# A change to a kernel

A Trainium2 kernel in raw Bass. Each change is traced through the code before it is run; then its result is given, and at the end why.

## The inputs

From the reference program:

~~~python
kernel_name = 'mk_xattn_seq_d2_seqx_r4_ddf4c1'
~~~

The reference program's inputs, by name, type and shape:

~~~text
x: float32 [4, 512, 256]
ctx_768: float32 [4, 1601, 192]
L0_xattn_Wq1: float32 [256, 1024]
L0_xattn_Wk1: float32 [256, 1024]
L0_xattn_Wv1: float32 [256, 1024]
L0_xattn_Wo1: float32 [1024, 256]
L0_xattn_bo1: float32 [256]
L0_xattn_Wq2: float32 [256, 1024]
L0_xattn_Wk2: float32 [192, 1024]
L0_xattn_Wv2: float32 [192, 1024]
L0_xattn_Wo2: float32 [1024, 256]
L0_xattn_bo2: float32 [256]
L0_xattn_Wp: float32 [256, 2048]
L0_xattn_bp: float32 [2048]
L0_xattn_Wf: float32 [1024, 256]
L0_xattn_bf: float32 [256]
L0_xattn_g1: float32 [256]
L0_xattn_b1: float32 [256]
L0_xattn_g2: float32 [256]
L0_xattn_b2: float32 [256]
L0_xattn_g3: float32 [256]
L0_xattn_b3: float32 [256]
L1_xattn_sq_w: float32 [256, 256]
L1_xattn_sk_w: float32 [256, 256]
L1_xattn_sv_w: float32 [256, 256]
L1_xattn_so_w: float32 [256, 256]
L1_xattn_so_b: float32 [256]
L1_xattn_cq_w: float32 [256, 256]
L1_xattn_ck_w: float32 [192, 256]
L1_xattn_cv_w: float32 [192, 256]
L1_xattn_co_w: float32 [256, 256]
L1_xattn_co_b: float32 [256]
L1_xattn_n1_g: float32 [256]
L1_xattn_n1_b: float32 [256]
L1_xattn_n2_g: float32 [256]
L1_xattn_n2_b: float32 [256]
L1_xattn_n3_g: float32 [256]
L1_xattn_n3_b: float32 [256]
L1_xattn_n4_g: float32 [256]
L1_xattn_n4_b: float32 [256]
L1_xattn_f1_w1: float32 [256, 1024]
L1_xattn_f1_b1: float32 [1024]
L1_xattn_f1_w2: float32 [1024, 256]
L1_xattn_f1_b2: float32 [256]
L1_xattn_f2_w1: float32 [256, 1024]
L1_xattn_f2_b1: float32 [1024]
L1_xattn_f2_w2: float32 [1024, 256]
L1_xattn_f2_b2: float32 [256]
~~~

## The kernel

This version passes the check below. Parts that the changes do not touch are left out, as marked.

~~~python
import math
from contextlib import ExitStack, suppress
from typing import Callable, NamedTuple
import concourse.bass as bass
from concourse import mybir
F32 = mybir.dt.float32
F32R = mybir.dt.float32r
ALU = mybir.AluOpType
ACT = mybir.ActivationFunctionType
AX = mybir.AxisListType
P = 128
B = 4
NQ = 512
DIM = 256
KT = DIM // P
CTX = 192
CROWS = 2 * P
CREST = CTX - P
SC = 1601
SCP = SC + 1
HEADS = 16
FF = 1024
FT = FF // P
W1_ = "L1_xattn_"
SBUF_ROOM = 205 * 1024
EPS = 1e-5
BANK = 512
class Attention:
    def __init__(self, name, layer, keys, cross):
        self.name, self.layer, self.keys, self.cross = name, layer, keys, cross
# ... lines 31 to 34 left out
        self.groups_b = HEADS // self.G
        self.NG = B * self.groups_b
# ... lines 37 to 40 left out
        self.scale = self.dh ** -0.5
# ... lines 42 to 44 left out
        self.rows = self.inner // self.groups_b
# ... lines 46 to 48 left out
        return [c for c in (2 * cp, 2 * cp + 1) if c < self.NC]
SELF0 = Attention("self0", 0, NQ, False)
# ... lines 51 to 61 stand in the diff
           ("L1_xattn_n1_g", 2), ("L1_xattn_n1_b", 2), ("L1_xattn_n2_g", 2), ("L1_xattn_n2_b", 2),
# ... lines 63 to 69 left out
def words(ap):
    return ap.bitcast(F32) if ap.dtype == F32R else ap
class Program:
    def __init__(self, nc, ins, out, keep):
        self.nc, self.ins, self.out, self.keep = nc, ins, out, keep
        self.phase_sems, self.old_sems, self.handles, self.old_handles = ExitStack(), ExitStack(), [], []
        self.done_sems, self.done_handles = ExitStack(), []
        def dram(name, shape, dt):
            return nc.dram_tensor(name, shape, dt, kind="Internal").ap()
# ... lines 79 to 93 left out
    def sbuf(self, name, shape, dt):
        return self.keep.enter_context(self.nc.sbuf_tensor(name, shape, dt))
    def sem(self, name):
        handle = self.phase_sems.enter_context(self.nc.semaphore(name))
        self.handles.append(handle)
        return handle
# ... lines 100 to 112 left out
    def clear(self, pool, handles):
        numbers = sorted(handle.num for handle in handles)
        first = 0
        for n in range(1, len(numbers) + 1):
            if n == len(numbers) or numbers[n] != numbers[n - 1] + 1:
                pool.sem_clear(range(numbers[first], numbers[n - 1] + 1))
                first = n
# ... lines 120 to 122 left out
def setup_phase(pr):
# ... lines 124 to 126 left out
    with ExitStack() as st:
        block = st.enter_context(nc.Block())
# ... lines 129 to 144 left out
def wide_projection(pr, name, attn, x_in, after=None, x_out=None, fill=False):
# ... lines 146 to 148 left out
    cross = a.cross
    ko = after[0].groups_b if after else 0
# ... lines 151 to 154 left out
    LAST = B - 1
    NX = 1 if after else 2
# ... lines 157 to 159 left out
    OP = 2
# ... lines 161 to 163 left out
    kvs = sorted(ks + vs, key=lambda step: (step[1] + 0.5) / len(ks if step[0] == "k" else vs))
# ... lines 165 to 167 left out
    def of(b, steps):
        return [(kind, m, b) for kind, m in steps] if 0 <= b < B else []
    front = [("after", 0), ("after", 1), ("residual", 0)]
    mean, var_, scale, shift = ([(kind, 0)] for kind in ("mean", "var", "scale", "shift"))
    context = [("context", 0), ("context", 1)]
    def sem(what):
        return pr.sem(f"{name}_{what}")
    w_raw = [sem(f"w_raw{s}") for s in range(8)]
    w_hi, w_split = sem("w_hi"), sem("w_split")
    x_loaded, x_stored, x_summed = ([sem(f"{what}{n}") for n in range(NX)] for what in
                                    ("x_loaded", "x_stored", "x_summed"))
    o_first, o_loaded = [sem(f"o_first{n}") for n in range(ko // OP)], sem("o_loaded")
    ctx_loaded, ctx_hi_done, ctx_split = sem("ctx_loaded"), sem("ctx_hi_done"), sem("ctx_split")
    d_tile, d_read, a_tile, a_read = sem("d_tile"), sem("d_read"), sem("a_tile"), sem("a_read")
# ... lines 182 to 188 left out
    with ExitStack() as st:
        def sb(what, shape, dt=F32):
            return st.enter_context(nc.sbuf_tensor(f"{name}_{what}", shape, dt))
        weights = []
        def weight(which, p, t, n):
            pair = [sb(f"{which}_{h}", [p, t, n], F32R) for h in ("hi", "lo")]
# ... lines 195 to 200 left out
        if after:
            wo = weight(after[1], P, ko, DIM)
            wq = weight(attn[3], P, KT, a.inner)
        x = [sb(f"x{n}", [P, KT, NQ]) for n in range(NX)]
        xc, sq = sb("xc", [P, KT, NQ]), sb("sq", [P, KT, NQ])
        ud = sq
        var = sb("var", [P, NQ])
        with nc.sbuf_tensor(f"{name}_k_raw", [P, 2, 1024], F32) as k_raw:
            pass
        sp_hi, sp_lo = sb("split_hi", [P, SPL, NQ], F32R), sb("split_lo", [P, SPL, NQ], F32R)
        with nc.sbuf_tensor(f"{name}_qv_raw", [P, 2 * NZ, 1024], F32) as qv_raw:
            pass
        z = [[sb(f"z{n}_{h}", [P, KT, NQ], F32R) for h in ("hi", "lo")] for n in range(NZ)]
        v_sb = sb("v_sb", [P, VPL, a.inner])
        if after:
            x_from = sb("x_from", [P, KT, NQ])
            o = [sb(f"o_{h}", [P, ko, NQ], F32R) for h in ("hi", "lo")]
        if cross:
            ctx_raw = sb("ctx_raw", [P, 2, SCP])
            c = [sb(f"c_{h}", [P, 2, SCP], F32R) for h in ("hi", "lo")]
# ... lines 221 to 226 left out
        pieces, split_by = [], {}
        for which, hi, lo, p, t, n in weights:
# ... lines 229 to 235 left out
        def split(first, last):
            return [("piece", i, 0) for i in range(split_by[first] if first else 0, split_by[last])]
        if after:
            parts = [[("load_o", n)] for n in range(ko // OP)]
            first = ks[:6] + [s for s in kvs if s not in ks[:6]]
# ... lines 241 to 272 left out
        block = st.enter_context(nc.Block())
        def product3(out, w, wsl, y, ysl, kts):
            n = 0
            for kt in range(kts):
                for wi, yi in ((0, 0), (0, 1), (1, 0)):
                    last = nc.tensor.matmul(out, w[wi][(slice(None), kt) + wsl], y[yi][(slice(None), kt) + ysl],
                                            start=(n == 0), stop=(n == 3 * kts - 1))
                    n += 1
            return last
# ... lines 282 to 291 left out
            def load_x(b):
                dst = x_from if after else x[b % NX]
                sp.dma_start(dst[:], x_in[b]).then_inc(x_loaded[b % NX], 16)
            def load_o(b):
                for h in range(2):
                    sp.dma_start(words(o[h][:]), pr.o[after[0].name][h][b * ko:(b + 1) * ko]
                                 .rearrange("g p n -> p g n")).then_inc(o_loaded, 16)
            def load_context(b):
                sp.dma_start(ctx_raw[:], pr.ins["ctx"][b]).then_inc(ctx_loaded, 16)
            def load_pieces(first, last):
                for _, i, _ in split(first, last):
                    sp.dma_start(pieces[i][3], pieces[i][0]).then_inc(w_raw[i], 16)
# ... lines 304 to 375 left out
        def _(pe):
            def free_d(step):
                if d_no[step] >= ND:
                    pe.wait_ge(d_read, d_no[step] - ND + 1)
                return d_bank(step)
# ... lines 381 to 384 left out
            for step in steps:
                kind, m, b = step
                if kind == "after" and b == 0:
                    if m:
                        continue
                    outs = [free_d(("after", t, b)) for t in range(KT)]
# ... lines 391 to 492 left out
        def _(dve):
            for step in steps:
# ... lines 495 to 498 left out
                if kind == "piece":
                    dve.wait_ge(w_hi, m + 1)
                    hi, lo, raw, stacked = pieces[m][1:]
# ... lines 502 to 511 left out
                        dve.wait_ge(d_tile, d_no["after", t, b] + 1)
                        nc.vector.scalar_tensor_tensor(out=xb[:, t, :], in0=d_bank(("after", t, b)),
                                                       scalar=pr.vcol(after[2], t), in1=x_from[:, t, :],
                                                       op0=ALU.add, op1=ALU.add).then_inc(x_summed[0], 1)
# ... lines 516 to 549 left out
                elif kind == "context":
                    dve.wait_ge(ctx_hi_done, KT * b + m + 1)
                    nc.vector.tensor_tensor(c[1][:, m], ctx_raw[:, m], c[0][:, m].bitcast(F32), ALU.subtract)\
                        .then_inc(ctx_split, 1)
                elif kind in ("q", "k"):
                    n, w = split_no[step], NQ if kind == "q" else k_place(m)[2]
                    dve.wait_ge(hi_done, n + 1)
# ... lines 557 to 571 stand in the diff
    slots = 3 if a.cross else 4
    shapes = {"k_stack": [P, 2, a.kp], "q_stack": [P, 2, NQ], "v": [P, a.NC, P]}
    return [n % slots for n in range(a.NG - slots, a.NG)], shapes
def narrow_regions(a):
    order, shapes = narrow_slots(a)
    slot = sum(tile_bytes(shape) for shape in shapes.values())
    dead = (len(order) - 1) * slot
    late = dead + slot + tile_bytes([P, 4, 4, BANK])
# ... lines 580 to 583 left out
def feed_phase(pr, name, after, ff, attn=None, x_in=None, x_out=None, before=None):
# ... lines 585 to 588 left out
    cross = a is not None and a.cross
    ko = after[0].groups_b
# ... lines 591 to 594 left out
    LAST = B - 1
# ... lines 596 to 601 left out
    def front(b):
        return [("after", 0, b), ("after", 1, b), ("residual", 0, b)] if b < B else []
    def norm(ln, b, part):
        return [(part, ln, b)] if 0 <= b < B else []
    def of(b, steps):
        return [(kind, m, b) for kind, m in steps] if 0 <= b < B else []
    def gates(b, m0, m1):
        return of(b, [("gate", m) for m in range(m0, m1)])
    kvs = sorted(ks + vs, key=lambda step: (step[1] + 0.5) / len(ks if step[0] == "k" else vs))
    outs = [("gate_end", 0), ("out", 0), ("out", 1), ("store_x", 0)]
# ... lines 612 to 624 left out
    def window_cross(b):
        held, now = (b, B) if b == LAST else (B, b if b else B)
        return (gates(b + 1, 0, 1) + norm(1, b, "mean") + of(b if b else B, [("context", 0)]) + gates(b + 1, 1, 2)
# ... lines 628 to 632 left out
                + of(b + 1, outs[1:2]) + norm(0, b + 2, "shift") + of(b + 1, outs[2:]))
    def takes_d(kind):
        return kind in ("after", "mean", "var", "q", "k", "out") or (kind == "gate" and geglu)
    def takes_a(kind):
        return kind in ("gate", "v")
    ND, NA = 4, 4
# ... lines 639 to 652 stand in the diff
    x_summed, centred = sem("x_summed"), sem("centred")
    squared, inverted, rooted, scaled = sem("squared"), sem("inverted"), sem("rooted"), sem("scaled")
    z_hi_done, z_done = sem("z_hi_done"), sem("z_done")
    u_hi, u_lo, hi_done = sem("u_hi"), sem("u_lo"), sem("hi_done")
# ... lines 657 to 659 left out
    with ExitStack() as st:
        room_at, room_ends = narrow_regions(before) if before else ({}, {})
        region_of = {what: region for region, tiles in FEED_PLACES.get(name, {}).items() for what in tiles}
        def put(what, shape, dt, at):
            with ExitStack() as below:
                if at:
                    below.enter_context(nc.sbuf_tensor(f"{name}_below_{what}", [P, at // 4], F32))
                return below.enter_context(nc.sbuf_tensor(f"{name}_{what}", shape, dt))
        def sb(what, shape, dt=F32):
            if not before:
                return st.enter_context(nc.sbuf_tensor(f"{name}_{what}", shape, dt))
            region = region_of.get(what, "top")
            at = room_at[region]
            room_at[region] += tile_bytes(shape)
            assert room_at[region] <= room_ends[region], (name, what, region)
            starts[what] = at
            return put(what, shape, dt, at)
# ... lines 677 to 679 left out
            pair = [sb(f"{which}_{h}", [p, t, n], F32R) for h in ("hi", "lo")]
            weights.append((which, pair[0], pair[1], p, t, n))
            return pair
        wo = weight(after[1], P, ko, DIM)
# ... lines 684 to 687 left out
        w2 = weight(ff[5], P, FT, DIM)
        if attn:
            wq = weight(attn[3], P, KT, a.inner)
# ... lines 691 to 696 stand in the diff
        ud = sq
# ... lines 698 to 710 stand in the diff
            sp_hi, sp_lo = sb("split_hi", [P, SPL, NQ], F32R), sb("split_lo", [P, SPL, NQ], F32R)
            v_sb = sb("v_sb", [P, VPL, a.groups_b * P])
            if cross:
                if not before:
                    with nc.sbuf_tensor(f"{name}_ctx_raw", [P, 2, SCP], F32) as ctx_raw:
                        pass
                c = [sb(f"c_{h}", [P, 2, SCP], F32R) for h in ("lo", "hi")][::-1]
                if before:
                    ctx_raw = put("ctx_raw", [P, 2, SCP], F32, starts["c_lo"])
# ... lines 720 to 724 left out
        pieces, split_by = [], {}
        for which, hi, lo, p, t, n in weights:
# ... lines 727 to 729 left out
            for t0 in range(0, t, step):
                for n0 in range(0, n, 1024):
                    t1, n1 = min(t, t0 + step), min(n, n0 + 1024)
                    stacked = for_context and t0 == 1
# ... lines 734 to 750 stand in the diff
            for b in range(B):
                steps += window_cross(b)
        elif attn:
            steps += norm(0, 0, "mean") + split(w_o, w_1) + norm(0, 0, "var") + split(w_1, w_last)
            steps += norm(0, 0, "scale") + norm(0, 0, "shift") + gates(0, 0, 4) + front(1) + gates(0, 4, 5)
            steps += norm(0, 1, "mean") + gates(0, 5, 7) + norm(0, 1, "var") + gates(0, 7, FT) + of(0, outs[:1])
            steps += norm(0, 1, "scale") + of(0, outs[1:2]) + norm(0, 1, "shift") + of(0, outs[2:])
# ... lines 758 to 766 stand in the diff
        d_no = {step: n for n, step in enumerate(s for s in steps if takes_d(s[0]))}
        a_no = {step: n for n, step in enumerate(s for s in steps if takes_a(s[0]))}
        split_no = {step: n for n, step in enumerate(s for s in steps if s[0] in "qk")}
        v_no = {step: n for n, step in enumerate(s for s in steps if s[0] == "v")}
        ln_no = {step[1:]: n for n, step in enumerate(s for s in steps if s[0] == "mean")}
# ... lines 772 to 776 left out
            return ps[:, ND + a_no[step] % NA, :]
# ... lines 778 to 797 stand in the diff
        def rest_of_piece(dve, m):
            dve.wait_ge(w_hi, m + 1)
            hi, lo, stacked = pieces[m][1], pieces[m][2], pieces[m][6]
            if stacked:
                nc.vector.tensor_tensor(hi[CREST:P], raw_piece(m)[CREST:P], hi[CREST:P].bitcast(F32),
# ... lines 803 to 812 stand in the diff
            for kt in range(kts):
                for wi, yi in ((0, 0), (0, 1), (1, 0)):
                    last = nc.tensor.matmul(out, w[wi][(slice(None), kt) + wsl], y[yi][(slice(None), kt) + ysl],
                                            start=(n == 0), stop=(n == 3 * kts - 1))
                    n += 1
            return last
        def product5(out, x_, xsl, y, ysl):
            pairs = [(x_[0][:, 0], y[0][:, 0]), (x_[0][:, 0], y[1][:, 0]), (x_[1][:, 0], y[0][:, 0]),
                     (x_[0][:, 1], y[0][:, 1])]
            rest = (x_[0], y[1]) if x_ is not c else (x_[1], y[0])
            pairs.append(tuple(t[:, 1] for t in rest))
            for n, (p_, r_) in enumerate(pairs):
                last = nc.tensor.matmul(out, p_[:, xsl], r_[:, ysl], start=(n == 0), stop=(n == 4))
            return last
        @block.sync
# ... lines 828 to 837 stand in the diff
                n, b = split_no[step], step[2]
                sp.wait_ge(d_read, d_no[step] + 1)
                for part, src in zip(scr, (sp_hi, sp_lo)):
                    flat = part.rearrange("(b g) r s -> b (g r) s", b=B)
                    sp.dma_start(flat[b, m * P:(m + 1) * P, c0:c0 + w], words(src[:, n % SPL, 0:w]))\
                        .then_inc(split_stored[n % SPL], 16)
            def load_pieces(first, last):
                for _, i, _ in split(first, last):
                    if i >= NR:
# ... lines 847 to 863 stand in the diff
                elif kind == "load_context":
                    sp.wait_ge(d_tile, ctx_last[b - 1] + 1)
                    sp.wait_ge(a_tile, v_last[b - 1] + 1)
                    load_context(b)
                elif kind == "store_x":
                    for t in ([slice(0, KT)] if b < LAST else [slice(t, t + 1) for t in range(KT)]):
                        sp.wait_ge(d_read, d_no["out", t.stop - 1, b] + 1)
                        sp.dma_start(x_out[b][:, t], x[b % 2][:, t]).then_inc(x_stored, 16)
# ... lines 872 to 886 left out
        @block.gpsimd
        def _(pool):
            if not before:
                pr.clear_old(pool)
            if attn:
                pad = v_sb[:].rearrange("p s (h m) -> p (s h) m", m=32)
                nc.gpsimd.memset(pad[:, :, 16:32], 0.0).then_inc(pad_done, 1)
                pool.wait_ge(pad_done, 1)
                nc.gpsimd.memset(pad[:, :, 16:17], 1.0).then_inc(pad_done, 1)
            if before:
                pool.wait_ge(x_stored, 16)
                pr.clear(pool, pr.done_handles)
        @block.tensor
        def _(pe):
            def free_d(step):
                if d_no[step] >= ND:
                    pe.wait_ge(d_read, d_no[step] - ND + 1)
                return d_bank(step)
            def free_a(step):
                if a_no[step] >= NA:
                    pe.wait_ge(a_read, a_no[step] - NA + 1)
                elif end and a_no[step] == NA - 1:
                    pe.wait_ge(*end.out_copied)
# ... lines 910 to 914 left out
            for step in steps:
                kind, m, b = step
                if kind == "after" and b == 0:
                    if m:
                        continue
                    pe.wait_ge(w_split, split_by[w_o])
                    if end:
                        pe.wait_ge(*end.maxima_read)
                    for kt in range(ko):
                        if kt % OP == 0:
                            pe.wait_ge(o_first[kt // OP], 32)
# ... lines 926 to 939 stand in the diff
                    else:
                        pe.wait_ge(x_summed, KT * (b + 1))
                    statistic(free_d(step), x[b % 2])
                elif kind == "var":
                    pe.wait_ge(squared, 2 * ln_no[m, b] + 2)
                    statistic(free_d(step), sq)
                elif kind == "gate":
                    if m == 0:
                        pe.wait_ge(w_split, split_by[w_1])
# ... lines 949 to 991 left out
        def _(act):
            def u_round(b, m):
                if m == 0 and b == 0:
                    act.wait_ge(w_split, len(pieces))
                if geglu:
                    act.wait_ge(d_read, d_no["gate", m, b] + 1)
                else:
                    act.wait_ge(a_read, a_no["gate", m, b] + 1)
                nc.scalar.copy(u[0][:, m, :], uf[:, gate_no(b, m) % GR, :]).then_inc(u_hi, 1)
# ... lines 1001 to 1010 stand in the diff
                        act.wait_ge(centred, 2 * ln_no[m, b] + n + 1)
                        nc.scalar.activation(sq[:, :, half], xc[:, :, half], ACT.Square).then_inc(squared, 1)
                elif kind == "scale":
                    for n, half in enumerate(HALVES):
                        act.wait_ge(inverted, 2 * ln_no[m, b] + n + 1)
                        nc.scalar.activation(var[:, half], var[:, half], ACT.Sqrt).then_inc(rooted, 1)
                elif kind == "shift":
                    if m == 0 and b:
                        act.wait_ge(a_tile, a_no["gate", FT - 1, b - 1] + 1)
                        if geglu:
                            act.wait_ge(d_tile, d_no["gate", FT - 1, b - 1] + 1)
# ... lines 1022 to 1032 left out
                elif kind == "gate":
                    g = gate_no(b, m)
                    act.wait_ge(a_tile, a_no[step] + 1)
                    if g >= GR and geglu:
                        act.wait_ge(d_read, d_no["gate", (g - GR) % FT, (g - GR) // FT] + 1)
                    elif g >= GR:
                        act.wait_ge(u_lo, g - GR + 1)
                    nc.scalar.activation(gate[:, g % GR, :], a_bank(step), ACT.Gelu,
                                         bias=pr.vcol(ff[4], FT * geglu + m)).then_inc(a_read, 1)
                    if m:
                        u_round(b, m - 1)
# ... lines 1044 to 1051 stand in the diff
                    if n >= SPL:
                        act.wait_ge(split_stored[n % SPL], 32 * (n // SPL))
                    nc.scalar.copy(sp_hi[:, n % SPL, 0:w], d_bank(step)[:, 0:w]).then_inc(hi_done, 1)
                elif kind == "v":
# ... lines 1056 to 1062 left out
                    nc.scalar.copy(dst, src).then_inc(a_read, 1)
        @block.vector
        def _(dve):
            def u_low(b, m):
                dve.wait_ge(u_hi, gate_no(b, m) + 1)
                nc.vector.tensor_tensor(u[1][:, m, :], uf[:, gate_no(b, m) % GR, :], u[0][:, m, :].bitcast(F32),
                                        ALU.subtract).then_inc(u_lo, 1)
            for step in steps:
                kind, m, b = step
                xb = x[b % 2]
# ... lines 1073 to 1082 stand in the diff
                    if b >= 2:
                        dve.wait_ge(x_stored, 16 * (b - 1))
                    for t in range(KT):
                        dve.wait_ge(d_tile, d_no["after", t, b] + 1)
                        nc.vector.scalar_tensor_tensor(out=xb[:, t, :], in0=d_bank(("after", t, b)),
                                                       scalar=pr.vcol(after[2], t), in1=x_from[:, t, :],
# ... lines 1089 to 1091 left out
                elif kind == "mean":
                    mean = d_bank(step)
# ... lines 1094 to 1121 left out
                elif kind == "gate":
                    g = gate_no(b, m)
                    if geglu:
                        dve.wait_ge(a_read, a_no[step] + 1)
                        if g >= GR:
                            dve.wait_ge(u_lo, g - GR + 1)
                        nc.vector.scalar_tensor_tensor(
                            out=uf[:, g % GR, :], in0=d_bank(step), scalar=pr.vcol(ff[4], m), in1=gate[:, g % GR, :],
                            op0=ALU.add, op1=ALU.mult).then_inc(d_read, 1)
                    if m:
                        u_low(b, m - 1)
# ... lines 1133 to 1141 stand in the diff
                elif kind in ("q", "k"):
                    n, w = split_no[step], NQ if kind == "q" else k_place(m)[2]
                    dve.wait_ge(hi_done, n + 1)
                    nc.vector.tensor_tensor(sp_lo[:, n % SPL, 0:w], d_bank(step)[:, 0:w],
                                            sp_hi[:, n % SPL, 0:w].bitcast(F32), ALU.subtract).then_inc(d_read, 1)
def attend_narrow(pr, name, a, block, ahead):
    nc = pr.nc
    pr.join_phase()
    NC, KP, S, NB, NG = a.NC, a.kp, a.keys, a.NB, a.NG
    SLOTS = 3 if a.cross else 4
    RC = 4
    PAIRS = 2 * 4 * NB
    NI = 2 * PAIRS
# ... lines 1155 to 1157 left out
    OS = 3
    T = NG * NC
    HALF = NQ // 2
    LAST = a.chunk_rows(NC - 1)
# ... lines 1162 to 1181 left out
    def sem(what):
        return pr.sem(f"{name}_{what}")
    loaded = [sem(f"loaded{s}") for s in range(SLOTS)]
# ... lines 1185 to 1187 left out
    item_done, item_read, max_done, turned = sem("item_done"), sem("item_read"), sem("max_done"), sem("turned")
    max_stored, row_loaded = ([sem(f"{what}{n}") for n in range(2)] for what in ("max_stored", "row_loaded"))
    st_done, exp_done, pv_done, pv_copied = sem("st_done"), sem("exp_done"), sem("pv_done"), sem("pv_copied")
    den_loaded, inv_loaded = ([sem(f"{what}{s}") for s in range(OS)] for what in ("den_loaded", "inv_loaded"))
    inverted, inv_stored, divided = sem("inverted"), sem("inv_stored"), sem("divided")
    sums_turned, inv_turned = sem("sums_turned"), sem("inv_turned")
# ... lines 1194 to 1199 stand in the diff
        kst, qst, v = {}, {}, {}
# ... lines 1201 to 1207 left out
        o_hi, o_lo = sb("o_hi", [P, OS, NQ], F32R), sb("o_lo", [P, OS, NQ], F32R)
# ... lines 1209 to 1221 left out
        def _(sp):
# ... lines 1223 to 1274 left out
            def store(n):
# ... lines 1276 to 1279 left out
                for dst, src in zip(pr.o[a.name], (o_hi, o_lo)):
                    sp.dma_start(dst[n], words(src[:, n % OS, :])).then_inc(o_stored[n % OS], 16)
            def at(step, n):
                if 0 <= n < NG:
                    step(n)
# ... lines 1285 to 1290 stand in the diff
                store_maxima(1)
            def groups_done(n):
                sp.wait_ge(st_done, n * E)
                sp.wait_ge(pv_done, 2 * n * NC)
# ... lines 1295 to 1307 stand in the diff
                    at(load_v, i + SLOTS - 1)
                    at(store_inverses, i - 1)
# ... lines 1310 to 1319 stand in the diff
                else:
                    at(load_maxima, i + 1)
                    at(load_kq, i + SLOTS - 1)
# ... lines 1323 to 1330 stand in the diff
            nc.gpsimd.memset(row_max[:], 0.0).then_inc(pad_set, 1)
            def divide(i):
                pool.wait_ge(pv_copied, i + 1)
# ... lines 1334 to 1410 left out
        def _(act):
# ... lines 1412 to 1415 left out
            def raw_copy(i):
# ... lines 1417 to 1419 left out
                nc.scalar.copy(o_full[:, i % OS, :], pv[:]).then_inc(pv_copied, 1)
            def high_part(i):
# ... lines 1422 to 1425 left out
                if i >= OS:
# ... lines 1427 to 1432 stand in the diff
                    raw_copy(i - 1)
# ... lines 1434 to 1438 left out
                for m in range(4):
                    e = 4 * tau + m
# ... lines 1441 to 1447 stand in the diff
        @block.vector
        def _(dve):
            def turn(i):
                dve.wait_ge(item_read, (i + 1) * NI)
# ... lines 1452 to 1486 left out
            for tau in range(T):
# ... lines 1488 to 1492 left out
                if not a.cross and tau >= INVERT_AT and (tau - INVERT_AT) % NC == 0:
# ... lines 1494 to 1500 stand in the diff
            dve.wait_ge(inv_turned, 1 if a.cross else NG)
            nc.vector.tensor_tensor(o_full[:, last, :], o_full[:, last, :], inv[:, last, :], ALU.mult)\
                .then_inc(last_divided, 1)
            dve.wait_ge(o_hi_done, NG)
# ... lines 1505 to 1512 stand in the diff
    end = attend_narrow(pr, names[0], a, block, ahead)
    with suppress(StopIteration):
        stage.send(end)
def attend_wide(pr, name, a):
    nc = pr.nc
    pr.start_phase()
    NC, NCP, KP, S, NB, NG = a.NC, a.NCP, a.kp, a.keys, a.NB, a.NG
    SLOTS = 3 if a.cross else 5
    RC = 3 if a.cross else 4
    OS = 3 if a.cross else 4
    PAIRS = 4 * NB
    NI = 2 * PAIRS
# ... lines 1525 to 1528 left out
    LAST = a.chunk_rows(NC - 1)
# ... lines 1530 to 1555 left out
    def sem(what):
        return pr.sem(f"{name}_{what}")
    loaded = [sem(f"loaded{s}") for s in range(SLOTS)]
# ... lines 1559 to 1561 left out
    item_done, item_read, max_done, turned = sem("item_done"), sem("item_read"), sem("max_done"), sem("turned")
    max_stored, row_loaded = ([sem(f"{what}{n}") for n in range(2)] for what in ("max_stored", "row_loaded"))
    st_done, exp_done, pv_done, pv_copied = sem("st_done"), sem("exp_done"), sem("pv_done"), sem("pv_copied")
# ... lines 1565 to 1567 left out
    o_stored = [sem(f"o_stored{s}") for s in range(OS)]
    with ExitStack() as st:
        def sb(what, shape, dt=F32):
            return st.enter_context(nc.sbuf_tensor(f"{name}_{what}", shape, dt))
# ... lines 1572 to 1584 left out
        o_hi, o_lo = sb("o_hi", [P, OS, NQ], F32R), sb("o_lo", [P, OS, NQ], F32R)
# ... lines 1586 to 1588 left out
        block = st.enter_context(nc.Block())
# ... lines 1590 to 1892 left out
        pr = Program(nc, ins, out, keep)
# ... lines 1894 to 1901 left out
        for _ in feed_phase(pr, "p2", x_in=pr.x, x_out=pr.x, after=(CROSS0, w0 + "Wo2", w0 + "bo2"),
                      ff=("geglu", w0 + "g3", w0 + "b3", w0 + "Wp", w0 + "bp", w0 + "Wf", w0 + "bf"),
                      attn=(SELF1, w1 + "n1_g", w1 + "n1_b", w1 + "sq_w", w1 + "sk_w", w1 + "sv_w")):
# ... lines 1905 to 1923 left out
    ctx = _np.zeros((B, SCP, CROWS), arr["ctx_768"].dtype)
# ... lines 1925 to 1938 left out
    ins = {n: nc.dram_tensor(n + "_in", t.shape, _mybir.dt.from_np(t.dtype), kind="ExternalInput").ap()
           for n, t in arrays.items()}
# ... lines 1941 to 1945 left out
~~~

## The check

Each version is built for the chip and then run in the instruction-level simulator with its race detector on. The run must end, and the outputs must be finite and agree with the reference within bounds. A version can fail by a data race, a semaphore race, a deadlock, NaN or inf, wrong values, a read of memory that it has not written, or a refusal by the build. The simulator fills memory that was never written with NaN and refuses most reads of bytes that still belong to an earlier tile.

## Change 1, to the kernel above

~~~diff
--- before.py
+++ after.py
@@ -51,11 +51,11 @@
 CROSS0 = Attention("cross0", 0, SC, True)
 SELF1 = Attention("self1", 1, NQ, False)
 CROSS1 = Attention("cross1", 1, SC, True)
-FEED_PLACES = {"p3": {"dead": ("o_hi", "o_lo", "c_lo"),
+FEED_PLACES = {"p3": {"dead": ("o0_hi", "o0_lo", "x_from", "xc", "sq"),
                       "late": (W1_ + "f1_w1_hi", W1_ + "f1_w1_lo", W1_ + "f1_w2_hi", W1_ + "f1_w2_lo", "x0", "x1", "var"),
                       "tail": ("u_lo", "gate", W1_ + "cq_w_hi", W1_ + "cq_w_lo")},
-               "p4": {"dead": ("u_hi", "x_from", "o_hi", "o_lo", W1_ + "co_w_hi", W1_ + "co_w_lo"),
-                      "late": ("u_lo",)}}
+               "p4": {"dead": ("u_hi", "x_from", "o0_hi", "o0_lo", W1_ + "co_w_hi", W1_ + "co_w_lo"),
+                      "late": ("u_lo", "gate")}}
 VECTORS = [("L0_xattn_bo1", 2), ("L0_xattn_bo2", 2), ("L0_xattn_bp", 16), ("L0_xattn_bf", 2),
            ("L0_xattn_g1", 2), ("L0_xattn_b1", 2), ("L0_xattn_g2", 2), ("L0_xattn_b2", 2),
            ("L0_xattn_g3", 2), ("L0_xattn_b3", 2), ("L1_xattn_so_b", 2), ("L1_xattn_co_b", 2),
@@ -557,15 +557,14 @@
                     nc.vector.tensor_tensor(sp_lo[:, n % SPL, 0:w], d_bank(step)[:, 0:w],
                                             sp_hi[:, n % SPL, 0:w].bitcast(F32), ALU.subtract).then_inc(d_read, 1)
 class Ahead(NamedTuple):
-    load_first_x_and_o: Callable
-    load_first_pieces: Callable
-    load_first_context: Callable
-    round_first_piece: Callable
-    rest_of_first_piece: Callable
+    load_early: Callable
+    load_first: Callable
+    round_early: Callable
+    rest_of_early: Callable
 class End(NamedTuple):
     maxima_read: tuple
     out_copied: tuple
-    o_stored: list
+    stored_by: Callable
 def tile_bytes(shape):
     return 4 * math.prod(shape[1:])
 def narrow_slots(a):
@@ -639,14 +638,17 @@
     GR = 2 if geglu else 3
     SPL = 4 if cross else 3
     VPL = 8 if cross else 4
-    NR = 4 if before else 8
+    NR = 16 if before else 8
+    NO = 2 if before and not attn else 1
+    EARLY = 0
     OP = 2
     def sem(what):
         return pr.sem(f"{name}_{what}")
     w_hi, w_split = sem("w_hi"), sem("w_split")
-    x_loaded, o_loaded, x_stored = sem("x_loaded"), sem("o_loaded"), sem("x_stored")
+    x_loaded, x_stored = sem("x_loaded"), sem("x_stored")
+    o_loaded = [sem(f"o_loaded{n}") for n in range(NO)]
     o_first = [sem(f"o_first{n}") for n in range(ko // OP)]
-    w_raw = [sem(f"w_raw{s}") for s in range(NR)]
+    w_raw = [sem(f"w_raw{s}") for s in range(8 if not before else 10 if cross else 5)]
     ctx_loaded, ctx_hi_done, ctx_split = sem("ctx_loaded"), sem("ctx_hi_done"), sem("ctx_split")
     d_tile, d_read, a_tile, a_read = sem("d_tile"), sem("d_read"), sem("a_tile"), sem("a_read")
     HALVES = [slice(0, NQ // 2), slice(NQ // 2, NQ)]
@@ -691,6 +693,7 @@
             if not cross:
                 wk = weight(attn[4], P, KT, a.inner)
                 wv = weight(attn[5], P, KT, a.inner)
+        o = [[sb(f"o{n}_{h}", [P, ko, NQ], F32R) for h in ("hi", "lo")] for n in range(NO)]
         x = [sb(f"x{n}", [P, KT, NQ]) for n in range(2)]
         x_from = sb("x_from", [P, KT, NQ])
         xc, sq = sb("xc", [P, KT, NQ]), sb("sq", [P, KT, NQ])
@@ -698,13 +701,12 @@
         var = sb("var", [P, NQ])
         z = [[sb(f"z{ln}_{h}", [P, KT, NQ], F32R) for h in ("hi", "lo")] for ln in range(1 + bool(attn))]
         ln_vectors = [x_[1:3] for x_ in (ff, attn) if x_]
-        o = [sb(f"o_{h}", [P, ko, NQ], F32R) for h in ("hi", "lo")]
         if not before:
             with nc.sbuf_tensor(f"{name}_w_raw", [P, NR, 1024], F32) as raw_rooms:
                 pass
         u = [sb(f"u_{h}", [P, FT, NQ], F32R) for h in ("hi", "lo")]
         if before:
-            raw_rooms = put("w_raw", [P, NR, 1024], F32, starts["u_hi"])
+            raw_rooms = put("w_raw", [P, 4, 1024], F32, starts["u_hi"])
         gate = sb("gate", [P, GR, NQ])
         uf = sb("uf", [P, GR, NQ]) if geglu else gate
         if attn:
@@ -734,17 +736,28 @@
                     pieces.append((src[:, t0:t1, n0:n1], hi[:, t0:t1, n0:n1], lo[:, t0:t1, n0:n1],
                                    p, t1 - t0, n1 - n0, stacked))
             split_by[which] = len(pieces)
+        if before:
+            EARLY = split_by[attn[5] if cross else after[1]]
+            big = [i for i in range(len(pieces)) if not (cross and 0 < i < EARLY)]
+            raw_at = {i: (n % 4, 0) for n, i in zip((0, *range(1 + cross, 9)), big)}
+            raw_at.update({i: (1, (i - 1) * 256) for i in range(len(pieces)) if i not in raw_at})
+            raw_after = [max((e for e in range(i) if raw_at[e][0] == raw_at[i][0] and i in big), default=None)
+                         for i in range(len(pieces))]
         def raw_piece(i):
             p, t, n = pieces[i][3:6]
+            if before:
+                room, first = raw_at[i]
+                return raw_rooms[0:p, room, first:first + t * n].rearrange("p (t n) -> p t n", t=t)
             return raw_rooms[0:p, i % NR, 0:t * n].rearrange("p (t n) -> p t n", t=t)
         def split(first, last):
             return [("piece", i, 0) for i in range(split_by[first] if first else 0, split_by[last])]
         w_o, w_1, w_last = after[1], ff[3], weights[-1][0]
         steps = split(None, w_o) + front(0)
         if cross:
-            steps += split(w_o, attn[5]) + norm(0, 0, "mean") + of(0, [("context", 0), ("context", 1)])
-            steps += norm(0, 0, "var") + of(0, kvs[:6]) + split(attn[5], w_last) + norm(0, 0, "scale")
-            steps += of(0, kvs[6:12]) + norm(0, 0, "shift") + of(0, kvs[12:]) + of(1, [("load_context", 0)])
+            steps += split(w_o, attn[5]) + of(0, kvs[:3]) + norm(0, 0, "mean") + of(0, kvs[3:7])
+            steps += norm(0, 0, "var") + of(0, kvs[7:12]) + norm(0, 0, "scale") + of(0, kvs[12:16])
+            steps += norm(0, 0, "shift") + split(attn[5], w_1) + of(0, kvs[16:]) + of(1, [("load_context", 0)])
+            steps += split(w_1, w_last)
             steps += front(1) + gates(0, 0, 2) + norm(0, 1, "mean") + gates(0, 2, 5) + norm(0, 1, "var")
             steps += gates(0, 5, FT) + of(0, outs[:1]) + norm(0, 1, "scale") + of(0, outs[1:2])
             steps += norm(0, 1, "shift") + of(0, outs[2:])
@@ -758,9 +771,9 @@
             for b in range(B):
                 steps += window_self(b)
         else:
-            steps += norm(0, 0, "mean") + norm(0, 0, "var") + split(w_o, w_last) + norm(0, 0, "scale")
-            steps += norm(0, 0, "shift") + gates(0, 0, 3) + front(1) + gates(0, 3, 4) + norm(0, 1, "mean")
-            steps += gates(0, 4, 6) + norm(0, 1, "var") + gates(0, 6, FT) + of(0, outs[:1]) + norm(0, 1, "scale")
+            steps += front(1)[:1] + norm(0, 0, "mean") + front(1)[1:] + norm(0, 0, "var") + split(w_o, w_last)
+            steps += norm(0, 0, "scale") + norm(0, 0, "shift") + gates(0, 0, 3) + norm(0, 1, "mean")
+            steps += gates(0, 3, 6) + norm(0, 1, "var") + gates(0, 6, FT) + of(0, outs[:1]) + norm(0, 1, "scale")
             steps += of(0, outs[1:2]) + norm(0, 1, "shift") + of(0, outs[2:])
             for b in range(LAST):
                 steps += window_plain(b)
@@ -778,20 +791,28 @@
         def gate_no(b, m):
             return b * FT + m
         block = st.enter_context(nc.Block())
-        def load_first_x_and_o(sp):
+        def load_piece(sp, i):
+            sp.dma_start(raw_piece(i), pieces[i][0]).then_inc(w_raw[i % NR], 16)
+        def load_early(sp):
+            for i in range(EARLY):
+                load_piece(sp, i)
+            if cross:
+                sp.dma_start(ctx_raw[:], pr.ins["ctx"][0]).then_inc(ctx_loaded, 16)
+        def load_first(sp):
             sp.dma_start(x_from[:], x_in[0]).then_inc(x_loaded, 16)
-            for _, i, _ in split(None, w_o):
-                sp.dma_start(raw_piece(i), pieces[i][0]).then_inc(w_raw[i], 16)
             for n, loaded in enumerate(o_first):
                 for h in range(2):
-                    sp.dma_start(words(o[h][:, n * OP:(n + 1) * OP]), pr.o[after[0].name][h][n * OP:(n + 1) * OP]
+                    sp.dma_start(words(o[0][h][:, n * OP:(n + 1) * OP]), pr.o[after[0].name][h][n * OP:(n + 1) * OP]
                                  .rearrange("g p n -> p g n")).then_inc(loaded, 16)
-        def load_first_pieces(sp):
-            for i in range(split_by[w_o], NR):
-                sp.dma_start(raw_piece(i), pieces[i][0]).then_inc(w_raw[i], 16)
-        def load_first_context(sp):
-            if cross:
-                sp.dma_start(ctx_raw[:], pr.ins["ctx"][0]).then_inc(ctx_loaded, 16)
+            for i in range(EARLY, len(pieces)):
+                if raw_after[i] is None:
+                    load_piece(sp, i)
+            for b in range(1, NO):
+                load_o(sp, b)
+        def load_o(sp, b):
+            for h in range(2):
+                sp.dma_start(words(o[b % NO][h][:]), pr.o[after[0].name][h][b * ko:(b + 1) * ko]
+                             .rearrange("g p n -> p g n")).then_inc(o_loaded[b % NO], 16)
         def round_piece(act, m):
             act.wait_ge(w_raw[m % NR], 16 * (m // NR + 1))
             nc.scalar.copy(pieces[m][1], raw_piece(m)).then_inc(w_hi, 1)
@@ -803,10 +824,27 @@
                                         ALU.subtract).then_inc(w_split, 1)
             else:
                 nc.vector.tensor_tensor(lo, raw_piece(m), hi.bitcast(F32), ALU.subtract).then_inc(w_split, 1)
+        def round_context(act, m, b):
+            act.wait_ge(ctx_loaded, 16 * (b + 1))
+            nc.scalar.copy(c[0][:, m], ctx_raw[:, m]).then_inc(ctx_hi_done, 1)
+        def rest_of_context(dve, m, b):
+            dve.wait_ge(ctx_hi_done, KT * b + m + 1)
+            nc.vector.tensor_tensor(c[1][:, m], ctx_raw[:, m], c[0][:, m].bitcast(F32), ALU.subtract)                .then_inc(ctx_split, 1)
+        def round_early(act):
+            for m in range(EARLY):
+                round_piece(act, m)
+            if cross:
+                for m in range(KT):
+                    round_context(act, m, 0)
+        def rest_of_early(dve):
+            for m in range(EARLY):
+                rest_of_piece(dve, m)
+            if cross:
+                for m in range(KT):
+                    rest_of_context(dve, m, 0)
         end = None
         if before:
-            end = yield block, Ahead(load_first_x_and_o, load_first_pieces, load_first_context,
-                                     lambda act: round_piece(act, 0), lambda dve: rest_of_piece(dve, 0))
+            end = yield block, Ahead(load_early, load_first, round_early, rest_of_early)
         tail_step = ("piece", split_by[ff[5]], 0) if FEED_PLACES.get(name, {}).get("tail") else None
         def product3(out, w, wsl, y, ysl, kts):
             n = 0
@@ -828,10 +866,6 @@
         def _(sp):
             def load_x(b):
                 sp.dma_start(x_from[:], x_in[b]).then_inc(x_loaded, 16)
-            def load_o(b):
-                for h in range(2):
-                    sp.dma_start(words(o[h][:]), pr.o[after[0].name][h][b * ko:(b + 1) * ko]
-                                 .rearrange("g p n -> p g n")).then_inc(o_loaded, 16)
             def load_context(b):
                 sp.dma_start(ctx_raw[:], pr.ins["ctx"][b]).then_inc(ctx_loaded, 16)
             def store_split(step, scr, m, c0, w):
@@ -847,17 +881,30 @@
                         sp.wait_ge(w_split, i - NR + 1)
                     sp.dma_start(raw_piece(i), pieces[i][0]).then_inc(w_raw[i % NR], 16)
             if before:
-                for i in range(NR, len(pieces)):
-                    sp.wait_ge(w_split, i - NR + 1)
-                    sp.dma_start(raw_piece(i), pieces[i][0]).then_inc(w_raw[i % NR], 16)
+                for i in range(EARLY, len(pieces)):
+                    if raw_after[i] is not None and raw_after[i] < EARLY:
+                        load_piece(sp, i)
             else:
-                load_first_x_and_o(sp)
+                load_x(0)
+                load_pieces(None, w_o)
+                for n, loaded in enumerate(o_first):
+                    for h in range(2):
+                        sp.dma_start(words(o[0][h][:, n * OP:(n + 1) * OP]), pr.o[after[0].name][h][n * OP:(n + 1) * OP]
+                                     .rearrange("g p n -> p g n")).then_inc(loaded, 16)
                 load_pieces(w_o, w_last)
             for step in steps:
                 kind, m, b = step
-                if kind == "after" and m == 1 and b < LAST:
+                if kind == "piece" and before and m >= EARLY:
+                    for i in range(EARLY, len(pieces)):
+                        if raw_after[i] == m:
+                            sp.wait_ge(w_split, m + 1)
+                            load_piece(sp, i)
+                elif kind == "after" and m == 1 and b + NO <= LAST:
+                    if end:
+                        for stored in end.stored_by((b + NO + 1) * ko):
+                            sp.wait_ge(*stored)
                     sp.wait_ge(d_tile, d_no[step] + 1)
-                    load_o(b + 1)
+                    load_o(sp, b + NO)
                 elif kind == "residual" and b < LAST:
                     sp.wait_ge(x_summed, KT * (b + 1))
                     load_x(b + 1)
@@ -926,14 +973,15 @@
                         for t in range(KT):
                             for wi, yi in ((0, 0), (0, 1), (1, 0)):
                                 last = nc.tensor.matmul(d_bank(("after", t, b)), wo[wi][:, kt, t * P:(t + 1) * P],
-                                                        o[yi][:, kt], start=(kt + wi + yi == 0),
+                                                        o[0][yi][:, kt], start=(kt + wi + yi == 0),
                                                         stop=(kt == ko - 1 and wi == 1))
                             if kt == ko - 1:
                                 last.then_inc(d_tile, 1)
                 elif kind == "after":
                     if m == 0:
-                        pe.wait_ge(o_loaded, 32 * b)
-                    product3(free_d(step), wo, (slice(m * P, (m + 1) * P),), o, (slice(None),), ko).then_inc(d_tile, 1)
+                        pe.wait_ge(o_loaded[b % NO], 32 * ((b + NO - 1) // NO))
+                    product3(free_d(step), wo, (slice(m * P, (m + 1) * P),), o[b % NO], (slice(None),), ko)\
+                        .then_inc(d_tile, 1)
                 elif kind == "mean":
                     if m:
                         pe.wait_ge(d_read, d_no["out", KT - 1, b] + 1)
@@ -1001,10 +1049,10 @@
             for step in steps:
                 kind, m, b = step
                 if step == tail_step:
-                    for stored in end.o_stored:
+                    for stored in end.stored_by(before.NG):
                         act.wait_ge(*stored)
                 if kind == "piece":
-                    if m or not before:
+                    if m >= EARLY:
                         round_piece(act, m)
                 elif kind == "mean":
                     for n, half in enumerate(HALVES):
@@ -1044,8 +1092,8 @@
                 elif kind == "gate_end":
                     u_round(b, FT - 1)
                 elif kind == "context":
-                    act.wait_ge(ctx_loaded, 16 * (b + 1))
-                    nc.scalar.copy(c[0][:, m], ctx_raw[:, m]).then_inc(ctx_hi_done, 1)
+                    if b or not before:
+                        round_context(act, m, b)
                 elif kind in ("q", "k"):
                     n, w = split_no[step], NQ if kind == "q" else k_place(m)[2]
                     act.wait_ge(d_tile, d_no[step] + 1)
@@ -1073,10 +1121,10 @@
                 if step in d_no and kind != "after":
                     dve.wait_ge(d_tile, d_no[step] + 1)
                 if step == tail_step:
-                    for stored in end.o_stored:
+                    for stored in end.stored_by(before.NG):
                         dve.wait_ge(*stored)
                 if kind == "piece":
-                    if m or not before:
+                    if m >= EARLY:
                         rest_of_piece(dve, m)
                 elif kind == "residual":
                     dve.wait_ge(x_loaded, 16 * (b + 1))
@@ -1133,9 +1181,8 @@
                 elif kind == "gate_end":
                     u_low(b, FT - 1)
                 elif kind == "context":
-                    dve.wait_ge(ctx_hi_done, KT * b + m + 1)
-                    nc.vector.tensor_tensor(c[1][:, m], ctx_raw[:, m], c[0][:, m].bitcast(F32), ALU.subtract)\
-                        .then_inc(ctx_split, 1)
+                    if b or not before:
+                        rest_of_context(dve, m, b)
                 elif kind == "out":
                     nc.vector.scalar_tensor_tensor(out=xb[:, m, :], in0=d_bank(step), scalar=pr.vcol(ff[6], m),
                                                    in1=xb[:, m, :], op0=ALU.add, op1=ALU.add).then_inc(d_read, 1)
@@ -1194,6 +1241,8 @@
     last_divided, last_low = sem("last_divided"), sem("last_low")
     o_hi_done, o_lo_done = sem("o_hi_done"), sem("o_lo_done")
     o_stored = [sem(f"o_stored{s}") for s in range(OS)]
+    def stored_by(groups):
+        return [(o_stored[s], 32 * len(range(s, groups, OS))) for s in range(OS)]
     with ExitStack() as st:
         def sb(what, shape, dt=F32):
             return st.enter_context(nc.sbuf_tensor(f"{name}_{what}", shape, dt))
@@ -1285,6 +1334,8 @@
             for n in range(SLOTS - 1):
                 load_kq(n)
                 load_v(n)
+                if n == 0 and not a.cross:
+                    ahead.load_early(sp)
             store_maxima(0)
             load_maxima(0)
             if not a.cross:
@@ -1295,13 +1346,9 @@
             for i in range(NG + 3):
                 if not a.cross and i == NG - 1:
                     groups_done(NG - 2)
-                    for n in range(a.groups_b):
-                        sp.wait_ge(o_stored[n % OS], 32 * (n // OS + 1))
-                    ahead.load_first_x_and_o(sp)
-                    ahead.load_first_pieces(sp)
-                elif not a.cross and i == NG:
-                    groups_done(NG - 1)
-                    ahead.load_first_context(sp)
+                    for stored in stored_by(a.groups_b):
+                        sp.wait_ge(*stored)
+                    ahead.load_first(sp)
                 if a.cross:
                     at(load_kq, i + SLOTS - 1)
                     at(load_sums, i - 1)
@@ -1310,10 +1357,10 @@
                     at(load_inverses, i - 1)
                     if i == NG - 1:
                         groups_done(NG - 1)
-                        for n in range(a.groups_b):
-                            sp.wait_ge(o_stored[n % OS], 32 * (n // OS + 1))
-                        ahead.load_first_x_and_o(sp)
-                        ahead.load_first_pieces(sp)
+                        for stored in stored_by(2 * a.groups_b):
+                            sp.wait_ge(*stored)
+                        ahead.load_early(sp)
+                        ahead.load_first(sp)
                     at(store_maxima, i + 1)
                     at(load_maxima, i + 1)
                     at(store, i - 1)
@@ -1323,8 +1370,6 @@
                     at(load_v, i + SLOTS - 1)
                     at(store_maxima, i + 2)
                     at(store, i - 3)
-            for s in range(OS):
-                sp.wait_ge(o_stored[s], 32 * len(range(s, NG, OS)))
         @block.gpsimd
         def _(pool):
             pr.clear_old(pool)
@@ -1427,6 +1472,8 @@
                     act.wait_ge(o_stored[i % OS], 32 * (i // OS))
                 nc.scalar.copy(o_hi[:, i % OS, :], o_full[:, i % OS, :]).then_inc(o_hi_done, 1)
             fill_rows()
+            if not a.cross:
+                ahead.round_early(act)
             for tau in range(T):
                 i, ch = divmod(tau, NC)
                 if ch == 1 and i:
@@ -1441,7 +1488,8 @@
                     act.wait_ge(st_done, e + 1)
                     nc.scalar.activation(prob[0:keys, tau % RC, m, :], ring[0:keys, score_place(e) % BANKS, :],
                                          ACT.Exp, scale=a.scale).then_inc(exp_done, 1)
-            ahead.round_first_piece(act)
+            if a.cross:
+                ahead.round_early(act)
             raw_copy(NG - 1)
             for i in range((T - 1 - HIGH_AT) // NC + 1, NG):
                 high_part(i)
@@ -1494,7 +1542,7 @@
                     invert_turned((tau - INVERT_AT) // NC)
             for i in range((T - 1 - INVERT_AT) // NC + 1, NG - 1):
                 invert(i)
-            ahead.rest_of_first_piece(dve)
+            ahead.rest_of_early(dve)
             turn_sums(NG - 1)
             invert_turned(NG - 1)
             last = (NG - 1) % OS
@@ -1505,8 +1553,7 @@
             nc.vector.tensor_tensor(o_lo[:, last, :], o_full[:, last, :], o_hi[:, last, :].bitcast(F32), ALU.subtract)\
                 .then_inc(last_low, 1)
     pr.end_join()
-    return End((item_read, NG * NI), (pv_copied, NG),
-               [(o_stored[s], 32 * len(range(s, NG, OS))) for s in range(OS)])
+    return End((item_read, NG * NI), (pv_copied, NG), stored_by)
 def narrow_then_feed(pr, names, a, **feed):
     stage = feed_phase(pr, names[1], before=a, **feed)
     block, ahead = next(stage)
~~~

### Trace

1. Hunks in order.
- FEED_PLACES: p3 "dead" now has o0_hi, o0_lo, x_from, xc, sq, and c_lo goes to "top". p4 "late" gains gate.
- Ahead and End: renamed callables; `stored_by` replaces the list.
- Constants: NR=16, NO=2 for p4, w_raw of 10 or 5, o_loaded as a list.
- `o` is made per slot and created before x. raw_rooms has 4 rooms.
- raw_at and raw_after maps; step lists for p3 and p4 reordered.
- load_piece, load_early, load_first, load_o, and the round/rest helpers.
- Feed sync: late pieces, and load_o guarded by `end.stored_by`.
- Tensor: o[b % NO] and a new o_loaded count.
- Scalar and vector: pieces and context 0 done early.
- Attend sync: early loads after group 0 in a2 and just before load_first in a3, load_first at i == NG-1, final o_stored waits removed.
- Attend scalar: early rounding moved ahead of the tau loop for a2. Returned End changed.

2. Piece numbers. For p3, wo [P,4,256] is one piece, and wk and wv give four pieces of 256 words. The offset `(i - 1) * 256` fills 1024 words in room 1. So EARLY=5. w1 [P,2,1024] gives 2, w2 [P,8,256] gives 2 and wq gives 1, ten in all, which matches `10 if cross`. p4 has 1+2+2=5, which matches 5. With NR=16, w_raw[i % NR] is w_raw[i] and each waits for 16. Indices close.

3. Rooms. For p3, big=[0,5,6,7,8,9] zipped with 0,2,3,4,5,6 gives rooms 0,2,3,0,1,2. raw_after: 5 and 6 None, 7 after 0, 8 after 4, 9 after 5. Piece 9 waits `w_split, m + 1` = 6, which is right. p4: rooms 0,1,2,3,0, and piece 4 after 0.

4. Do pieces 7 and 8 overwrite rooms 0 and 1 without a wait? `raw_after[i] < EARLY` leads to load_piece with no w_split wait. In program order it follows SP's store of the last group. Vector issues `ahead.rest_of_early(dve)` before the instructions that end in last_low, and each rest_of_piece waits on w_hi. The body of store is not printed; if it waits for the last low part, the strict FIFO of VectorE stated in the Trainium skill (PSUM, Engine vs sequencer instructions) puts the room reads first. Nothing printed contradicts that.

5. Does load_first touch a live slot? SELF1 has k_stack 4096, q_stack 4096 and v 2048 bytes, so a slot is 10240 and dead is 30720. At i == NG-1, `groups_done(NG - 2)` covers groups 0 to 13, so slots 0 and 1, bytes 0 to 20480, are free while group 14 may use slot 2. o0_hi takes 0 to 8192, o0_lo runs to 16384 and x_from to 20480, an exact fit. xc and sq, to 28672, are written only in the feed. The move of `o` in front of x_from does this. Pieces 5 and 6 go to rooms at u_hi in "top".

6. Space. "top" of p3 loses x_from, xc, sq (12288) and gains c_lo (12816), +528 bytes. The region's end is left out, so no sum can be formed. "late" for p3 is 43008 bytes, as before.

7. Context 0. ctx_raw shares c_lo's address. round_context copies to c_hi on ScalarE, then rest_of_context waits ctx_hi_done m+1 and writes c_lo in place, element for element. Context 0 is done once, early, and the step list holds no context step at b=0, so counts stay at KT*b+m+1. kvs before the context steps find c already complete once the tensor engine waits ctx_split. Closed as far as printed.

8. o_loaded. p3: NO=1, b=1 waits 32*1, b=3 waits 96, the old counts. p4: b=1 uses o_loaded[1] at 32*(2//2)=32, b=2 uses o_loaded[0] at 32*(3//2)=32, b=3 uses o_loaded[1] at 32*(4//2)=64. load_first preloads b=1, after `stored_by(2 * a.groups_b)`. These match the increments.

9. Removed block: `for s in range(OS): sp.wait_ge(o_stored[s], 32 * len(range(s, NG, OS)))` at the end of the attend sync stream. Its replacement is `for stored in end.stored_by((b + NO + 1) * ko)` in the feed. For p3, ko=4: b=0 waits for 8 groups, b=1 for 12, b=2 for 16. Data ordering is right: batch b+1 of pr.o has landed before load_o.

10. Are those semaphores still valid when waited on? The feed's gpsimd stream has `pool.wait_ge(x_stored, 16)` then `pr.clear(pool, pr.done_handles)`. The attention's o_stored are phase semaphores of the attend part. The lines of join_phase and end_join that fill done_handles are left out, yet the name, the call `pr.end_join()` right after the attention, and the guard on the feed's first store all fit clearing the attention's semaphores there.

11. Place the waits of p3 against that clear. The SP queue reads steps in order. The prologue holds front(0), front(1), then `norm(0, 1, "shift") + of(0, outs[2:])`, whose last entry is store_x for batch 0. So waits for b=0 and b=1 precede it. The windows come after, and front(2) can only be there: window_cross(0) has norm(0, 2, "shift"). SP issues the store of batch 0 (`x_stored` +16), and only later meets ("after", 1, 2), where it waits on o_stored for all 16 groups: 32*6=192, 32*5=160, 32*5=160.

12. Gpsimd needs only x_stored at 16, about 2 µs plus the transfer time after the store by the Trainium skill (DMA: Bandwidth & Descriptors). SP meanwhile passes steps of window 0. Nothing makes the clear wait for SP. The clear then sets o_stored to 0, no later store increments it, and SP waits for 192 for ever. Tensor then lacks o_loaded for batch 3 and everything stops.

13. p4 for comparison: NO=2, the waits are at b=0 (12) and b=1 (16), both before store_x of batch 0, so it escapes. The tail_step waits of scalar and vector in p3 are at piece 9, before any output. Only p3's b=2 wait lies past the clear.

14. Weighing: rooms, slots, piece counts and o counts hold. The wait on o_stored at p3's b=2 comes after the clear of the attention's semaphores, subject to the unprinted contents of done_handles. The likely event is a wait for 192 on a cleared semaphore, so the run should stop; the same fault could instead be reported as an unordered clear and wait. The forecast is a hang.

Verdict before the run: it deadlocks (chance of passing: 27 in 100).

### Result

The version failed with a semaphore race.

~~~text
SemaphoreRace: Pool (I-30454) clears semaphore 100:a2_o_stored1 from 160 to 0 and is not ordered after SP (I-30242)'s wait for it >= 160, which this update can make false again: on hardware the wait may pass before that, after it, or never.
~~~

## Trying a fix

Steps 11 and 12 found it: SP's wait for 160 on `a2_o_stored1` is slot 1's five stores of 16 groups, asked at p3's b=2. The b=1 step must take that full wait, before the `store_x` whose `x_stored` releases Pool's clear.

~~~diff
--- before.py
+++ after.py
@@ -901,6 +901,6 @@
                             load_piece(sp, i)
                 elif kind == "after" and m == 1 and b + NO <= LAST:
-                    if end:
-                        for stored in end.stored_by((b + NO + 1) * ko):
+                    if end and b < 2:
+                        for stored in end.stored_by(before.NG if b else (NO + 1) * ko):
                             sp.wait_ge(*stored)
                     sp.wait_ge(d_tile, d_no[step] + 1)
~~~

SP now meets its last `o_stored` wait at b=1, before it issues batch 0's store, so `x_stored` orders the clear after it. The b=2 load in p3 stays covered by that wait, and p4's counts remain 12 and 16 groups. All stores were issued earlier, so no cycle arises. The risks left are a hidden race in the raw rooms of pieces 7 and 8, which rests on an unprinted store body, and the unprinted space total. Chance of passing: 82 in 100.

The patched version passed the check.

In the patched code SP's last `o_stored` wait stands ahead of batch 0's store, and the run reports no race; the patched version was not run on a chip. That `x_stored` gates this clear rests on step 10's reading, because the lines that fill `done_handles` are left out; the message's clear of `a2_o_stored1` by Pool and the passing run agree with it. This cures the fault, but p3's load for batch 2, which reads groups 8 to 11, now waits for all 16 groups, although 12 would do for its data. "The b=1 step must" is too strong: a full wait in the `store_x` branch, ahead of the first `sp.dma_start`, would also do, provided that the wait at b=2 is dropped.

## Why change 1 failed

The rule comes from the message: a clear must be ordered after every wait that it can make false. The code before the change kept it with the loop over `o_stored` at the end of the attention's SP stream, ahead of any `store_x`. Change 1 removed that loop. A chip could be harmed: if the clear comes first, no later store raises the semaphore and SP stays stuck (not run).

The trace in hindsight. Steps 9 to 11 found the pair. Step 12 went wrong. From "Nothing makes the clear wait for SP" it went on to "The clear then sets o_stored to 0", with SP waiting for ever, which assumes that the clear wins. The same lines also allow SP to pass the wait first, since all 16 groups may already be stored; no printed line fixes the order. A wait and a clear with no order between them are a semaphore race, and the check runs with a race detector, which here reported the clear against SP's wait. Step 14 named "an unordered clear and wait" as the alternative and ranked it below the hang, although the hang holds on only some schedules and the missing order on all. The recounts of pieces, rooms, slot bytes and `o_loaded` values in steps 2, 3, 5 and 8 hold.

To carry over. When waits on a phase's semaphores move into the next phase, check that whatever gates the clear is ordered after every moved wait, on each engine that has one. If it does not, forecast a semaphore race where the wait passes before the clear, and a hang where the clear comes first and nothing raises the semaphore again.
